# Second and third adjacency sweeps: fewer unsplit tiles, residual subtraction shared between GpSimd and VectorE through PSUM, deeper split ring, new SBUF overlay

A Trainium2 kernel in raw Bass, reviewed for correctness before it was run.

## The reference

~~~python
import numpy as np
import jax
import jax.numpy as jnp
def _softmax(x, axis=-1):
    return jax.nn.softmax(x, axis=axis)
def _gelu(x):
    return jax.nn.gelu(x, approximate=True)
def _silu(x):
    return jax.nn.silu(x)
def _sigmoid(x):
    return jax.nn.sigmoid(x)
def _layernorm(x, axis=-1, eps=1e-05):
    m = jnp.mean(x, axis=axis, keepdims=True)
    v = jnp.var(x, axis=axis, keepdims=True)
    return (x - m) / jnp.sqrt(v + eps)
def _scatter_add(tgt, idx, src, axis=0):
    return tgt.at[idx].add(src)
def _segment_sum(src, seg, n):
    return jax.ops.segment_sum(src, seg, n)
kernel_name = 'mk_adj_preln_d2_adj_r2_643c5d'
def setup_inputs(seed: int=0):
    np.random.seed(seed)
    _w = jnp.asarray
    def _rec_inputs():
        import jax
        import jax.numpy as jnp
        _gk = jax.random.key(seed)
        x = -0.000929 + 1 * jax.random.normal(jax.random.fold_in(_gk, 1), (4096, 128), jnp.float32)
        _w = (1.0 + jnp.arange(4096, dtype=jnp.float32)) ** (-0.5)
        _w = _w / _w.mean()
        _pij = jnp.clip(0.00195312 * _w[:, None] * _w[None, :], 0.0, 1.0)
        _a = jax.random.uniform(jax.random.fold_in(_gk, 2), (4096, 4096)) < _pij
        _a = jnp.logical_or(_a, jnp.eye(4096, dtype=bool))
        _af = _a.astype(jnp.float32)
        _af = _af * jax.random.uniform(jax.random.fold_in(_gk, 3), (4096, 4096), jnp.float32, 0.05, 1)
        adj = _af
        return (x, adj)
    x, adj = _rec_inputs()
    def _L0_gnn_setup():
        import jax, jax.numpy as jnp
        import numpy as np
        N, E, D = (4096, 4096, 128)
        key = jax.random.key(seed)
        k1, k2 = jax.random.split(key)
        X = jax.random.normal(k1, (N, D), dtype=jnp.float32)
        H = jax.random.uniform(k2, (N, E), dtype=jnp.float32)
        return {'X': X, 'H': H}
    _L0_gnn_all = _L0_gnn_setup()
    _L0_gnn_in = {k: v for k, v in _L0_gnn_all.items() if k in ()}
    del _L0_gnn_all
    def _L1_gnn_setup():
        import jax, jax.numpy as jnp
        import numpy as np
        N = 8192
        U = 128
        AVG_DEGREE = 32
        key = jax.random.key(seed)
        kx, ka, kw = jax.random.split(key, 3)
        x = jax.random.normal(kx, (N, U), dtype=jnp.float32)
        adj = (jax.random.uniform(ka, (N, N)) < AVG_DEGREE / N).astype(jnp.float32)
        W = jax.random.normal(kw, (U, U), dtype=jnp.float32) * 0.05
        b = jnp.zeros((U,), dtype=jnp.float32)
        return {'x': x, 'adj': adj, 'W': W, 'b': b}
    _L1_gnn_all = _L1_gnn_setup()
    _L1_gnn_in = {k: v for k, v in _L1_gnn_all.items() if k in ('W', 'b')}
    del _L1_gnn_all
    return {'x': x, 'adj': adj, 'L1_gnn_W': _L1_gnn_in['W'], 'L1_gnn_b': _L1_gnn_in['b']}
def reference(x, adj, L1_gnn_W, L1_gnn_b):
    import jax
    import jax.numpy as jnp
    def _L0_gnn_ref(X, H):
        import jax, jax.numpy as jnp
        import numpy as np
        N, E, D = (4096, 4096, 128)
        msg = jnp.matmul(H.T, X)
        inv_deg = 1.0 / H.sum(axis=0)
        inv_deg = jnp.where(jnp.isinf(inv_deg), 0.0, inv_deg)
        return msg * inv_deg[:, None]
    def _L1_gnn_ref(x, adj, W, b):
        import jax, jax.numpy as jnp
        import numpy as np
        N = 8192
        U = 128
        AVG_DEGREE = 32
        adj = jax.lax.stop_gradient(adj)
        neigh1 = adj @ x
        x1 = jax.nn.swish(neigh1 @ W + b)
        neigh2 = adj @ x1
        x2 = jax.nn.swish(neigh2 @ W + b)
        return x2
    h = jnp.maximum(_layernorm(x, axis=-1), 0.0)
    x = x + _L0_gnn_ref(h, adj)
    h = jnp.maximum(_layernorm(x, axis=-1), 0.0)
    x = x + _L1_gnn_ref(h, adj, L1_gnn_W, L1_gnn_b)
    return x
_drawn_inputs = setup_inputs
def setup_inputs(seed=0):
    import zlib
    import numpy as np
    out = dict(_drawn_inputs(seed))
    spreads = {'L1_gnn_b': (0.0, 0.1)}
    factors = {}
    for name, (base, spread) in spreads.items():
        noise = np.random.default_rng([zlib.crc32(name.encode()), seed]).standard_normal(out[name].shape)
        drawn = base * np.exp(spread * noise) if base else spread * noise
        out[name] = jnp.asarray(drawn.astype(out[name].dtype))
    for name, factor in factors.items():
        out[name] = (out[name] * factor).astype(out[name].dtype)
    return out
~~~

## The kernel before

This version passed the check below.

~~~python
import concourse.bass as bass
from concourse import mybir
from contextlib import ExitStack
P = 128
N = 4096
NT = N // P
EPS = 1e-5
FLT_MAX = 3.4028234663852886e38
QUARTERS = 4
QC = N // QUARTERS
PAIRS = NT // 2
RAW1 = 5
RISE = 14
RING1 = 5
HEAD = ((0, 4), (4, 16), (16, 32))
WHOLE1 = (0, 1, 4, 7, 10, 13, 15)
WHOLE1_LAST = (0, 1, 4, 7, 10, 12, 13, 14, 15)
WHOLE1_FIRST = (0, 1, 2, 3, 4, 5, 7, 10, 13, 15)
LATE_ROWS = (2, 3, 5)
SPLIT_ROWS = (6, 8, 9, 11, 12, 14) + LATE_ROWS
SB = 32
BC = QC // (P // SB)
GROUP = 512
GB = GROUP // SB
GROUPS = N // GROUP
UC = 2
QU = 4
QT = QU * UC
WHOLE3 = (0, 3, 6, 9, 12, 15)
SPLIT3 = tuple(j for j in range(QUARTERS * QU) if j not in WHOLE3)
RAW3 = 4
TURN = 5
RING3 = 3
ORDER = (0, 1, 2, 3, 4, 5, 6, 7, 7, 6, 0, 1, 2, 3, 4, 5)
FIRST = ((0, 0), (0, 1), (0, 2), (1, 0), (1, 1), (1, 2), (0, 3), (1, 3))
PIECES = FIRST + tuple((n, q) for n in range(2, 2 * GROUPS) for q in range(QUARTERS))
SWEEP2 = GROUPS * QUARTERS
UNITS3 = QU * len(PIECES)
EARLY3 = (60, 61, 62, 63)
AHEAD3 = (1, 2)
PIECE0_SP, PIECE0_ACT = (53, 55), (53, 56)
KEPT = range(SWEEP2, SWEEP2 + RAW3)
STORE_AT = (47, 55, 63)
SP_BLOCKS, ACT_BLOCKS = (0, 1), (2, 3)
def build(nc, x_in, adj, w_in, b_in, out):
    f32, f32r = mybir.dt.float32, mybir.dt.float32r
    ALU, ACT = mybir.AluOpType, mybir.ActivationFunctionType
    adj_rows = adj.rearrange("(q p m) c -> p q m c", p=P, m=QT)
    adj_blocks = adj.rearrange("(t p) c -> p t c", p=SB)
    x_nodes = x_in.rearrange("(q p m) d -> p q m d", p=P, m=QT)
    out_nodes = out.rearrange("(q p m) d -> p q m d", p=P, m=QT)
    ctx = ExitStack()
    with ctx:
        def sb(name, shape, dt=f32, into=ctx):
            return into.enter_context(nc.sbuf_tensor(name, shape, dt))
        def ps(name, shape):
            return ctx.enter_context(nc.psum_tensor(name, shape, f32))
        def sem(name):
            return ctx.enter_context(nc.semaphore(name))
        x = sb("x", [P, NT, P])
        ident = sb("ident", [P, P])
        w = sb("w", [P, P])
        bias = sb("bias", [P, P])
        ones = sb("ones", [P, 2])
        consts = sb("consts", [P, 3])
        f2_hi = sb("f2_hi", [P, UC * len(SPLIT3), P], f32r)
        f2_lo = sb("f2_lo", [P, UC * len(SPLIT3), P], f32r)
        f2_w = sb("f2_w", [P, UC * len(WHOLE3), P])
        stats = sb("stats", [P, 16, 6])
        mv = sb("mv", [P, NT, 2])
        norm = sb("norm", [P, 4, NT])
        deg, inv_deg = sb("deg", [P, QT]), sb("inv_deg", [P, QT])
        sweep1, sweep2 = ExitStack(), ExitStack()
        a_hi = sb("a_hi", [P, RING1, QC], f32r, into=sweep1)
        a_lo = sb("a_lo", [P, RING1, QC], f32r, into=sweep1)
        h_hi = sb("h_hi", [P, 2 * len(SPLIT_ROWS), P], f32r, into=sweep1)
        h_lo = sb("h_lo", [P, 2 * len(SPLIT_ROWS), P], f32r, into=sweep1)
        raw1 = sb("raw1", [P, RAW1, 2, QC], into=sweep1)
        h = sb("h", [P, NT, P], into=sweep1)
        msgT = sb("msgT", [P, QC], into=sweep1)
        degs = sb("degs", [P, QC], into=sweep1)
        u = sb("u", [P, QT, P], into=sweep1)
        sweep1.close()
        raw3 = {n: sb(f"raw3_{n}", [P, GB, BC], into=sweep2) for n in (1, 2)}
        at_hi = sb("at_hi", [P, RING3, UC, GROUP], f32r, into=sweep2)
        at_lo = sb("at_lo", [P, RING3, UC, GROUP], f32r, into=sweep2)
        spare = sb("spare", [P, 512], into=sweep2)
        raw3[3] = sb("raw3_3", [P, GB, BC], into=sweep2)
        f3_hi = sb("f3_hi", [P, UC * len(SPLIT3), P], f32r, into=sweep2)
        f3_lo = sb("f3_lo", [P, UC * len(SPLIT3), P], f32r, into=sweep2)
        f3_w = sb("f3_w", [P, UC * len(WHOLE3), P], into=sweep2)
        nT = sb("nT", [P, 2, QC], into=sweep2)
        zs = sb("zs", [P, 2, QT, P], into=sweep2)
        gap = sb("gap", [P, 5 * 512], into=sweep2)
        raw3[0] = sb("raw3_0", [P, GB, BC], into=sweep2)
        turned = sb("turned", [P, TURN, UC, GROUP], into=sweep2)
        sweep2.close()
        m_ps = ps("m_ps", [P, QC])
        dg = ps("dg", [P, 2, QC])
        tp = ps("tp", [P, 2, 512])
        x_loaded = [sem(f"x_loaded{b}") for b in range(len(HEAD))]
        w_loaded, b_loaded = sem("w_loaded"), sem("b_loaded")
        consts_set, consts_ready = sem("consts_set"), sem("consts_ready")
        raw1_loaded = [sem(f"raw1_loaded{n}") for n in range(RAW1)]
        mv_ready = sem("mv_ready")
        norm_ready = sem("norm_ready")
        h_ready = sem("h_ready")
        h_lo_ready = sem("h_lo_ready")
        late_rounded = sem("late_rounded")
        hi1_done, lo1_done = sem("hi1_done"), sem("lo1_done")
        deg_added = sem("deg_added")
        degs_ready = sem("degs_ready")
        main1_done, rest1_done = sem("main1_done"), sem("rest1_done")
        half_done = sem("half_done")
        msgT_copied = sem("msgT_copied")
        msg_turned = sem("msg_turned")
        inv_ready = sem("inv_ready")
        u_ready = sem("u_ready")
        relu_done = sem("relu_done")
        h2_ready = sem("h2_ready")
        dve_step, act_step, pool_step = sem("dve_step"), sem("act_step"), sem("pool_step")
        raw3_loaded = [sem(f"raw3_loaded{n}") for n in range(RAW3)]
        t3_done = sem("t3_done")
        hi3_done, lo3_done = sem("hi3_done"), sem("lo3_done")
        main3_done, rest3_done = sem("main3_done"), sem("rest3_done")
        n_copied = sem("n_copied")
        xw_done = sem("xw_done")
        z_ready = sem("z_ready")
        x1_split, x1_ready = sem("x1_split"), sem("x1_ready")
        silu_done = sem("silu_done")
        y_ready = sem("y_ready")
        y_out = [sem("y_out0"), sem("y_out1")]
        block = ctx.enter_context(nc.Block())
        def whole1(v):
            return v % PAIRS in {0: WHOLE1_FIRST, QUARTERS - 1: WHOLE1_LAST}.get(v // PAIRS, WHOLE1)
        splits1 = [v for v in range(QUARTERS * PAIRS) if not whole1(v)]
        def split1(v):
            return splits1.index(v)
        def split_before(v):
            return sum(s < v for s in splits1)
        def whole3(unit):
            return PIECES[unit // QU][1] * QU + unit % QU in WHOLE3
        splits3 = [unit for unit in range(UNITS3) if not whole3(unit)]
        def split3(unit):
            return splits3.index(unit)
        def last_unit(n):
            return max(QU * i + QU - 1 for i in range(len(PIECES)) if PIECES[i][0] == n)
        def first_unit(n):
            return min(QU * i for i in range(len(PIECES)) if PIECES[i][0] == n)
        def piece_loads(i):
            return i // RAW3 + (1 if i < SWEEP2 else 0)
        def pair_of(n):
            return n // 2
        def group_after(unit, later):
            ends = [n for n in range(2 * GROUPS) if last_unit(n) == unit - later]
            return ends[0] if ends else None
        def compact(tiles, kind):
            return UC * kind.index(tiles // UC) + tiles % UC
        def split_tiles(q):
            return sum(UC for j in SPLIT3 if j < q * QU)
        def turned_free(eng, unit):
            back = unit - TURN
            if back >= 0:
                if whole3(back):
                    eng.wait_ge(main3_done, back + 1)
                else:
                    eng.wait_ge(lo3_done, split3(back) + 1)
        def raw3_free(eng, i):
            if i in (1, 2):
                eng.wait_ge(main1_done, splits1[-1] + 1)
                eng.wait_ge(lo1_done, 2 * len(splits1))
                eng.wait_ge(rest1_done, len(splits1))
            elif i == 3:
                eng.wait_ge(main1_done, QUARTERS * PAIRS - 2)
                eng.wait_ge(deg_added, QUARTERS * PAIRS - 2)
            elif i >= RAW3:
                eng.wait_ge(t3_done, QU * (i - RAW3 + 1))
        def load3(eng, i, blocks):
            n, q = PIECES[i]
            rows = slice(ORDER[n] * GB, (ORDER[n] + 1) * GB)
            raw3_free(eng, i)
            for b in blocks:
                eng.dma_start(raw3[i % RAW3][b * SB:(b + 1) * SB],
                              adj_blocks[:, rows, q * QC + b * BC:q * QC + (b + 1) * BC])\
                   .then_inc(raw3_loaded[i % RAW3], 16)
        def parts(r):
            return (0, 1) if r == GROUPS - 1 else (0,)
        def tiles(r, part):
            n = QT // len(parts(r))
            return slice(part * n, (part + 1) * n)
        def store(eng, r, part):
            q, m = ORDER[2 * r] // 2, tiles(r, part)
            eng.wait_ge(y_ready, r - QUARTERS + part + 1)
            eng.dma_start(out_nodes[:, q, m], zs[:, r % 2, m]).then_inc(y_out[r % 2], 16)
        def turned_nodes(dst, half=None):
            nodes = slice(0, P) if half is None else slice(half * P // 2, (half + 1) * P // 2)
            return dst.rearrange("d (m p) -> d m p", p=P)[:, :, nodes]
        def natural(src):
            return src.rearrange("d (p m) -> d m p", m=QT)
        @block.sync
        def _(sp):
            def load1(v):
                q, k = v // PAIRS, v % PAIRS
                if v >= RAW1:
                    back = v - RAW1
                    sp.wait_ge(deg_added, back + 1)
                    if whole1(back):
                        sp.wait_ge(main1_done, back + 1)
                    else:
                        sp.wait_ge(lo1_done, 2 * split1(back) + 2)
                rows, m = 2 * k // QT, 2 * k % QT
                sp.dma_start(raw1[:, v % RAW1], adj_rows[:, rows, m:m + 2, q * QC:(q + 1) * QC])\
                  .then_inc(raw1_loaded[v % RAW1], 16)
            def load_nodes(b, q, m0, m1):
                sp.dma_start(x[:, q * QT + m0:q * QT + m1], x_nodes[:, q, m0:m1]).then_inc(x_loaded[b], 16)
            load_nodes(0, 0, 0, QT // 2)
            load1(0)
            load_nodes(1, 0, QT // 2, QT)
            load_nodes(1, 1, 0, QT)
            load1(1)
            load1(2)
            load_nodes(2, 2, 0, QT)
            load_nodes(2, 3, 0, QT)
            for v in range(3, QUARTERS * PAIRS):
                load1(v)
                if v in PIECE0_SP:
                    load3(sp, 0, SP_BLOCKS[PIECE0_SP.index(v):][:1])
            for i in range(1, len(PIECES)):
                if i not in KEPT:
                    load3(sp, i, SP_BLOCKS)
                if i in STORE_AT:
                    store(sp, GROUPS // 2 + STORE_AT.index(i), 0)
            store(sp, GROUPS - 1, 0)
            for r in (0, 1):
                sp.wait_ge(y_out[r], 16 * sum(len(parts(n)) for n in range(QUARTERS + r, GROUPS, 2)))
        @block.tensor
        def _(pe):
            def main1(v, half):
                q, k = v // PAIRS, v % PAIRS
                cols = slice(half * 512, (half + 1) * 512)
                acc = m_ps[:, cols]
                if half == 0:
                    pe.wait_ge(raw1_loaded[v % RAW1], 16 * (v // RAW1 + 1))
                    if whole1(v):
                        pe.wait_ge(h_ready, 2 * k + 2)
                    else:
                        pe.wait_ge(h_lo_ready, SPLIT_ROWS.index(k) + 1)
                if k == 0 and q > 0:
                    pe.wait_ge(msgT_copied, 2 * (q - 1) + half + 1)
                for i in range(2):
                    first = k == 0 and i == 0
                    if whole1(v):
                        last = k == PAIRS - 1 and i == 1 and whole1(v - 1)
                        mm = pe.matmul(acc, h[:, 2 * k + i], raw1[:, v % RAW1, i, cols], start=first, stop=last)
                    else:
                        r, s = 2 * SPLIT_ROWS.index(k) + i, 2 * split1(v) + i
                        if half == 0:
                            pe.wait_ge(hi1_done, s + 1)
                        pe.matmul(acc, h_hi[:, r], a_hi[:, s % RING1, cols], start=first, stop=False)
                        mm = pe.matmul(acc, h_lo[:, r], a_hi[:, s % RING1, cols], start=False, stop=False)
                if half == 1:
                    mm.then_inc(main1_done, 1)
                elif k == PAIRS - 1 and whole1(v - 1):
                    mm.then_inc(half_done, 1)
            def rest1(v, half):
                k = v % PAIRS
                cols = slice(half * 512, (half + 1) * 512)
                for i in range(2):
                    r, s = 2 * SPLIT_ROWS.index(k) + i, 2 * split1(v) + i
                    if half == 0:
                        pe.wait_ge(lo1_done, s + 1)
                    mm = pe.matmul(m_ps[:, cols], h_hi[:, r], a_lo[:, s % RING1, cols], start=False,
                                   stop=k == PAIRS - 2 and i == 1)
                if half == 0 and k == PAIRS - 2:
                    mm.then_inc(half_done, 1)
                if half == 1:
                    mm.then_inc(rest1_done, 1)
            def pair1(v):
                before = v % PAIRS > 0 and not whole1(v - 1)
                if v % PAIRS == PAIRS - 1:
                    for half in range(2):
                        main1(v, half)
                        if before:
                            rest1(v - 1, half)
                else:
                    main1(v, 0)
                    main1(v, 1)
                    if before:
                        rest1(v - 1, 0)
                        rest1(v - 1, 1)
            def turn_message(q, part):
                if part == 0:
                    pe.wait_ge(degs_ready, q + 1)
                    pe.wait_ge(u_ready, 2 * q)
                    for m in range(QT):
                        mm = pe.matmul(tp[:, 1, m:m + 1], degs[:, m * P:(m + 1) * P],
                                       ones[:, 0:1], start=True, stop=True)
                    mm.then_inc(msg_turned, 1)
                    pe.wait_ge(msgT_copied, 2 * q + 2)
                else:
                    pe.wait_ge(inv_ready, q + 1)
                for m in range(QT // 2):
                    t = part * (QT // 2) + m
                    mm = pe.transpose(tp[:, part, m * P:(m + 1) * P], msgT[:, t * P:(t + 1) * P], ident[:, :])
                mm.then_inc(msg_turned, 1)
            def main3(unit):
                n, q = PIECES[unit // QU]
                j = q * QU + unit % QU
                f_hi, f_lo, f_w = (f2_hi, f2_lo, f2_w) if n < GROUPS else (f3_hi, f3_lo, f3_w)
                acc = dg[:, 0, (n % 2) * 512:(n % 2 + 1) * 512]
                first = unit == first_unit(n)
                if first and n < 2:
                    pe.wait_ge(degs_ready, QUARTERS)
                elif first:
                    pe.wait_ge(n_copied, n - 1)
                if n == 0 and unit % QU == 0:
                    pe.wait_ge(h2_ready, q + 1)
                if n == GROUPS and unit % QU == 0:
                    pe.wait_ge(x1_ready, q + 1)
                if whole3(unit):
                    pe.wait_ge(t3_done, unit + 1)
                    for c in range(UC):
                        mm = pe.matmul(acc, f_w[:, UC * WHOLE3.index(j) + c], turned[:, unit % TURN, c],
                                       start=first and c == 0, stop=False)
                else:
                    s, r = split3(unit) % RING3, UC * SPLIT3.index(j)
                    pe.wait_ge(hi3_done, split3(unit) + 1)
                    for c in range(UC):
                        pe.matmul(acc, f_hi[:, r + c], at_hi[:, s, c], start=first and c == 0, stop=False)
                        mm = pe.matmul(acc, f_lo[:, r + c], at_hi[:, s, c], start=False, stop=False)
                mm.then_inc(main3_done, 1)
            def rest3(unit):
                n, q = PIECES[unit // QU]
                s, r = split3(unit) % RING3, UC * SPLIT3.index(q * QU + unit % QU)
                f_hi = f2_hi if n < GROUPS else f3_hi
                pe.wait_ge(lo3_done, split3(unit) + 1)
                for c in range(UC):
                    mm = pe.matmul(dg[:, 0, (n % 2) * 512:(n % 2 + 1) * 512], f_hi[:, r + c], at_lo[:, s, c],
                                   start=False, stop=unit + 1 == last_unit(n) and c == UC - 1)
                mm.then_inc(rest3_done, 1)
            def xw(r):
                pe.wait_ge(n_copied, 2 * r + 2)
                pe.wait_ge(z_ready, r)
                for part in parts(r):
                    for m in range(QT)[tiles(r, part)]:
                        mm = pe.matmul(m_ps[:, m * P:(m + 1) * P], nT[:, r % 2, m * P:(m + 1) * P], w[:, :],
                                       start=True, stop=True)
                    mm.then_inc(xw_done, 1)
            pe.wait_ge(consts_ready, 1)
            for _ in range(RISE):
                pe.matmul(tp[:, 0, 0:P], ident[:, :], ident[:, :], start=True, stop=True)
            for v in range(QUARTERS * PAIRS):
                pair1(v)
                if v >= PAIRS and v % PAIRS == 2:
                    turn_message(v // PAIRS - 1, 0)
                if v >= PAIRS and v % PAIRS == 9:
                    turn_message(v // PAIRS - 1, 1)
            pe.wait_ge(w_loaded, 16)
            for unit in range(UNITS3):
                main3(unit)
                if unit > 0 and not whole3(unit - 1):
                    rest3(unit - 1)
                if unit == 1:
                    turn_message(QUARTERS - 1, 0)
                if unit == 7:
                    turn_message(QUARTERS - 1, 1)
                ended = group_after(unit, 4)
                if ended is not None and ended % 2 == 1:
                    xw(pair_of(ended))
            xw(GROUPS - 1)
        @block.scalar
        def _(act):
            act.dma_start(w[:, :], w_in).then_inc(w_loaded, 16)
            act.dma_start(bias[:, :], b_in.rearrange("(a d) -> a d", a=1).to_broadcast([P, P])).then_inc(b_loaded, 16)
            def relu(dst, src, t):
                return act.activation(dst, src, ACT.Relu, bias=norm[:, 3, t:t + 1], scale=norm[:, 2, t:t + 1])
            def norm_rows(k):
                for b in range(len(HEAD)):
                    if HEAD[b][0] == 2 * k:
                        act.wait_ge(norm_ready, b + 1)
                for t in (2 * k, 2 * k + 1):
                    if k in splits1:
                        relu(h_hi[:, 2 * SPLIT_ROWS.index(k) + t % 2], x[:, t], t)
                    relu(h[:, t], x[:, t], t).then_inc(h_ready, 1)
            def round_late(k):
                r = 2 * SPLIT_ROWS.index(k)
                act.wait_ge(h_ready, 2 * k + 2)
                act.activation(h_hi[:, r:r + 2], h[:, 2 * k:2 * k + 2], ACT.Copy).then_inc(late_rounded, 1)
            def hi1(v):
                act.wait_ge(raw1_loaded[v % RAW1], 16 * (v // RAW1 + 1))
                for i in range(2):
                    s = 2 * split1(v) + i
                    if s >= RING1:
                        act.wait_ge(main1_done, splits1[(s - RING1) // 2] + 1)
                        act.wait_ge(lo1_done, s - RING1 + 1)
                    act.activation(a_hi[:, s % RING1], raw1[:, v % RAW1, i], ACT.Copy).then_inc(hi1_done, 1)
            def copy_message(q):
                act.wait_ge(msg_turned, 3 * q)
                act.wait_ge(half_done, q + 1)
                act.activation(turned_nodes(msgT[:, :], 0), natural(m_ps[:, 0:512]), ACT.Copy).then_inc(msgT_copied, 1)
                act.wait_ge(main1_done, (q + 1) * PAIRS)
                act.wait_ge(rest1_done, split_before((q + 1) * PAIRS))
                act.activation(turned_nodes(msgT[:, :], 1), natural(m_ps[:, 512:1024]), ACT.Copy).then_inc(msgT_copied, 1)
            def relu2(q):
                act.wait_ge(norm_ready, len(HEAD) + q + 1)
                act.wait_ge(h2_ready, q)
                for m in range(QT):
                    t = q * QT + m
                    if t // UC in SPLIT3:
                        relu(f2_hi[:, compact(t, SPLIT3)], x[:, t], t)
                        ins = relu(u[:, compact(t, SPLIT3) - split_tiles(q)], x[:, t], t)
                    else:
                        ins = relu(f2_w[:, compact(t, WHOLE3)], x[:, t], t)
                ins.then_inc(relu_done, 1)
            def hi3(unit):
                s = split3(unit)
                act.wait_ge(t3_done, unit + 1)
                if s == 0:
                    act.wait_ge(main1_done, splits1[-1] + 1)
                    act.wait_ge(rest1_done, len(splits1))
                if s >= RING3:
                    act.wait_ge(main3_done, splits3[s - RING3] + 1)
                    act.wait_ge(lo3_done, s - RING3 + 1)
                act.activation(at_hi[:, s % RING3], turned[:, unit % TURN], ACT.Copy).then_inc(hi3_done, 1)
            def copy_n(n):
                r = pair_of(n)
                act.wait_ge(main3_done, last_unit(n) + 1)
                act.wait_ge(rest3_done, split3(last_unit(n) - 1) + 1)
                act.wait_ge(xw_done, r - 1) if r >= 2 else None
                half = ORDER[n] % 2
                act.activation(turned_nodes(nT[:, r % 2], half),
                               natural(dg[:, 0, (n % 2) * 512:(n % 2 + 1) * 512]), ACT.Copy).then_inc(n_copied, 1)
            def silu(r, part=0):
                z = zs[:, r % 2, tiles(r, part)]
                act.wait_ge(z_ready, r + part + 1)
                act.activation(z, z, ACT.Silu).then_inc(silu_done, 1)
            def x1_hi(r):
                act.wait_ge(silu_done, r + 1)
                for mm in range(QU):
                    j, tiles = r * QU + mm, slice(UC * mm, UC * mm + UC)
                    dst = f3_w if j in WHOLE3 else f3_hi
                    at = UC * (WHOLE3 if j in WHOLE3 else SPLIT3).index(j)
                    ins = act.activation(dst[:, at:at + UC], zs[:, r % 2, tiles], ACT.Copy)
                ins.then_inc(x1_split, 1)
            normed = 0
            for v in splits1:
                while normed < PAIRS and normed < v + 3:
                    norm_rows(normed)
                    normed += 1
                if v == splits1[split_before(PAIRS)]:
                    for late in LATE_ROWS:
                        round_late(late)
                if v >= PAIRS and v == splits1[split_before(v // PAIRS * PAIRS)]:
                    copy_message(v // PAIRS - 1)
                hi1(v)
                if v >= 2 * PAIRS and v == splits1[split_before(v // PAIRS * PAIRS)]:
                    relu2(v // PAIRS - 2)
                if v in PIECE0_ACT:
                    load3(act, 0, ACT_BLOCKS[PIECE0_ACT.index(v):][:1])
            load3(act, 1, ACT_BLOCKS)
            load3(act, 2, ACT_BLOCKS)
            for unit in AHEAD3:
                hi3(unit)
            relu2(QUARTERS - 2)
            copy_message(QUARTERS - 1)
            for unit in range(UNITS3):
                if not whole3(unit) and unit not in AHEAD3:
                    hi3(unit)
                i = unit // QU + RAW3 - 1
                if unit == 1:
                    load3(act, 3, ACT_BLOCKS)
                if unit % QU == 0 and RAW3 <= i < len(PIECES) and i not in KEPT:
                    load3(act, i, ACT_BLOCKS)
                if unit == 17:
                    relu2(QUARTERS - 1)
                ended = group_after(unit, 4)
                if ended is not None:
                    copy_n(ended)
                ended = group_after(unit, 9)
                if ended is not None and ended % 2 == 1:
                    silu(pair_of(ended))
                    if ended < GROUPS:
                        x1_hi(pair_of(ended))
            copy_n(2 * GROUPS - 1)
            for part in parts(GROUPS - 1):
                silu(GROUPS - 1, part)
            store(act, GROUPS - 1, 1)
        @block.vector
        def _(dve):
            count = [0]
            def step(ins):
                count[0] += 1
                ins.then_inc(dve_step, 1)
                dve.wait_ge(dve_step, count[0])
            def statistics(src, tiles, ready):
                dve.wait_ge(mv_ready, ready)
                for n, t in enumerate(tiles):
                    ins = dve.bn_stats(stats[:, n, :], src[:, t])
                step(ins)
                for n, t in enumerate(tiles):
                    ins = dve.bn_aggr(mv[:, t, :], stats[:, n, :])
                return ins
            def head(b):
                dve.wait_ge(x_loaded[b], 16 if b == 0 else 32)
                statistics(x, range(*HEAD[b]), b).then_inc(mv_ready, 1)
            def add_degrees(v):
                src = raw1[:, v % RAW1]
                dve.wait_ge(raw1_loaded[v % RAW1], 16 * (v // RAW1 + 1))
                if v % PAIRS == 0:
                    if v > 0:
                        dve.wait_ge(degs_ready, v // PAIRS)
                    dve.tensor_copy(dg[:, :, :], src).then_inc(deg_added, 1)
                else:
                    dve.wait_ge(deg_added, v)
                    dve.tensor_tensor(dg[:, :, :], src, dg[:, :, :], ALU.add).then_inc(deg_added, 1)
            def sum_degrees(q):
                dve.wait_ge(deg_added, (q + 1) * PAIRS)
                dve.wait_ge(msg_turned, 3 * q)
                total = turned_nodes(degs[:, :])
                step(dve.tensor_copy(total, natural(dg[:, 0, :])))
                dve.tensor_tensor(total, natural(dg[:, 1, :]), total, ALU.add).then_inc(degs_ready, 1)
            def invert(q):
                total, inv, finite = (tp[:, 1, n * QT:(n + 1) * QT] for n in range(3))
                clamped = deg[:, :]
                dve.wait_ge(msg_turned, 3 * q + 1)
                step(dve.reciprocal(inv, total))
                step(dve.tensor_scalar(clamped, inv, -FLT_MAX, FLT_MAX, ALU.max, ALU.min))
                step(dve.tensor_tensor(finite, inv, clamped, ALU.is_equal))
                dve.tensor_tensor(inv_deg[:, :], clamped, finite, ALU.mult).then_inc(inv_ready, 1)
            def add_message(q, part):
                dve.wait_ge(msg_turned, 3 * q + 2 + part)
                dve.wait_ge(inv_ready, q + 1)
                for m in range(QT // 2):
                    k = part * (QT // 2) + m
                    row = x[:, q * QT + k, :]
                    ins = dve.scalar_tensor_tensor(out=row, in0=tp[:, part, m * P:(m + 1) * P],
                                                   scalar=inv_deg[:, k:k + 1], in1=row, op0=ALU.mult, op1=ALU.add)
                ins.then_inc(u_ready, 1)
            def node_statistics(q, part):
                dve.wait_ge(u_ready, 2 * q + part + 1)
                k = q * QT + part * (QT // 2)
                ins = statistics(x, range(k, k + QT // 2), len(HEAD) + q)
                if part == 1:
                    ins.then_inc(mv_ready, 1)
            def turn3(unit):
                i, m = unit // QU, unit % QU * UC
                if unit % QU == 0:
                    dve.wait_ge(raw3_loaded[i % RAW3], 16 * (P // SB) * piece_loads(i))
                turned_free(dve, unit)
                src = raw3[i % RAW3].rearrange("p t (c m) -> p m t c", m=QT)[:, m:m + UC]
                dst = turned[:, unit % TURN].rearrange("p m (t r) -> p m t r", r=SB)
                dve.transpose(dst, src).then_inc(t3_done, 1)
            def add_bias(r, part=0):
                m = tiles(r, part)
                dve.wait_ge(xw_done, r + part + 1)
                if r == 0:
                    dve.wait_ge(b_loaded, 16)
                if 2 <= r < QUARTERS + 2:
                    dve.wait_ge(x1_ready, r - 1)
                elif r >= QUARTERS + 2:
                    dve.wait_ge(y_out[r % 2], 16)
                dve.tensor_tensor(zs[:, r % 2, m], m_ps[:, :].rearrange("p (t d) -> p t d", d=P)[:, m],
                                  bias[:, :].rearrange("p (a d) -> p a d", a=1)
                                  .to_broadcast([P, QT // len(parts(r)), P]), ALU.add).then_inc(z_ready, 1)
            def residual(r, part=0):
                q, m = ORDER[2 * r] // 2, tiles(r, part)
                y = zs[:, r % 2, m]
                dve.wait_ge(silu_done, r + part + 1)
                dve.tensor_tensor(y, y, x[:, q * QT:(q + 1) * QT][:, m], ALU.add).then_inc(y_ready, 1)
            head(0)
            head(1)
            for v in range(QUARTERS * PAIRS):
                add_degrees(v)
                if v == 0:
                    head(2)
                q, k = v // PAIRS - 1, v % PAIRS
                if q >= 0:
                    if k == 7:
                        invert(q)
                    if k == 8:
                        add_message(q, 0)
                    if k == 9:
                        node_statistics(q, 0)
                    if k == 12:
                        add_message(q, 1)
                    if k == 13:
                        node_statistics(q, 1)
                if k == PAIRS - 1:
                    sum_degrees(q + 1)
                if v in EARLY3:
                    turn3(EARLY3.index(v))
            last = QUARTERS - 1
            for unit in range(len(EARLY3), UNITS3):
                turn3(unit)
                if unit == 7:
                    invert(last)
                if unit == 8:
                    add_message(last, 0)
                if unit == 9:
                    node_statistics(last, 0)
                if unit == 12:
                    add_message(last, 1)
                if unit == 13:
                    node_statistics(last, 1)
                ended = group_after(unit, 9)
                if ended is not None and ended % 2 == 1:
                    add_bias(pair_of(ended))
                ended = group_after(unit, 14)
                if ended is not None and ended % 2 == 1 and ended >= GROUPS:
                    residual(pair_of(ended))
            for part in parts(GROUPS - 1):
                add_bias(GROUPS - 1, part)
            for part in parts(GROUPS - 1):
                residual(GROUPS - 1, part)
        @block.gpsimd
        def _(pool):
            for n, value in enumerate((EPS, -1.0, -0.5)):
                pool.memset(consts[:, n:n + 1], value)
            pool.memset(ones[:, :], 1.0)
            pool.memset(ident[:, :], 0.0).then_inc(consts_set, 1)
            pool.wait_ge(consts_set, 1)
            pool.affine_select(out=ident[:, :], in_=ident[:, :], compare_op=ALU.not_equal, fill=1.0,
                               base=0, pattern=[[-1, P]], channel_multiplier=1).then_inc(consts_ready, 1)
            def scale_shift(lo, hi, n):
                eps, minus, power = (consts[:, m:m + 1].to_broadcast([P, hi - lo]) for m in range(3))
                pool.wait_ge(mv_ready, n + 1)
                pool.tensor_tensor(norm[:, 0, lo:hi], mv[:, lo:hi, 1], eps, ALU.add)
                pool.tensor_tensor(norm[:, 1, lo:hi], mv[:, lo:hi, 0], minus, ALU.mult).then_inc(pool_step, 1)
                pool.wait_ge(pool_step, 2 * n + 1)
                pool.tensor_tensor(norm[:, 2, lo:hi], norm[:, 0, lo:hi], power, ALU.pow).then_inc(pool_step, 1)
                pool.wait_ge(pool_step, 2 * n + 2)
                pool.tensor_tensor(norm[:, 3, lo:hi], norm[:, 1, lo:hi], norm[:, 2, lo:hi], ALU.mult)\
                    .then_inc(norm_ready, 1)
            def lo_h(k):
                r = 2 * SPLIT_ROWS.index(k)
                pool.wait_ge(h_ready, 2 * k + 2)
                if k in LATE_ROWS:
                    pool.wait_ge(late_rounded, LATE_ROWS.index(k) + 1)
                pool.tensor_tensor(h_lo[:, r:r + 2], h[:, 2 * k:2 * k + 2], h_hi[:, r:r + 2].bitcast(f32),
                                   ALU.subtract).then_inc(h_lo_ready, 1)
            def lo1(v):
                for i in range(2):
                    s = 2 * split1(v) + i
                    pool.wait_ge(hi1_done, s + 1)
                    if s >= RING1:
                        pool.wait_ge(rest1_done, (s - RING1) // 2 + 1)
                    pool.tensor_tensor(a_lo[:, s % RING1], raw1[:, v % RAW1, i], a_hi[:, s % RING1].bitcast(f32),
                                       ALU.subtract).then_inc(lo1_done, 1)
            def lo_h2(q):
                tiles = slice(split_tiles(q), split_tiles(q + 1))
                pool.wait_ge(relu_done, q + 1)
                pool.tensor_tensor(f2_lo[:, tiles], u[:, 0:split_tiles(q + 1) - split_tiles(q)],
                                   f2_hi[:, tiles].bitcast(f32), ALU.subtract).then_inc(h2_ready, 1)
            def lo3(unit):
                s = split3(unit)
                pool.wait_ge(hi3_done, s + 1)
                if s >= RING3:
                    pool.wait_ge(rest3_done, s - RING3 + 1)
                pool.tensor_tensor(at_lo[:, s % RING3], turned[:, unit % TURN], at_hi[:, s % RING3].bitcast(f32),
                                   ALU.subtract).then_inc(lo3_done, 1)
            def lo_x1(r):
                pool.wait_ge(x1_split, r + 1)
                split = [mm for mm in range(QU) if r * QU + mm in SPLIT3]
                for mm in split:
                    at = UC * SPLIT3.index(r * QU + mm)
                    ins = pool.tensor_tensor(f3_lo[:, at:at + UC], zs[:, r % 2, UC * mm:UC * mm + UC],
                                             f3_hi[:, at:at + UC].bitcast(f32), ALU.subtract)
                ins.then_inc(x1_ready, 1)
            for b, (lo, hi) in enumerate(HEAD):
                scale_shift(lo, hi, b)
            for v in splits1:
                q, k = v // PAIRS, v % PAIRS
                if q == 0:
                    lo_h(k)
                if v == splits1[split_before(PAIRS)]:
                    for late in LATE_ROWS:
                        lo_h(late)
                lo1(v)
                if q >= 1 and k == 14:
                    scale_shift((q - 1) * QT, q * QT, len(HEAD) + q - 1)
                if q >= 2 and k == 3:
                    lo_h2(q - 2)
            scale_shift((QUARTERS - 2) * QT, (QUARTERS - 1) * QT, len(HEAD) + QUARTERS - 2)
            for unit in AHEAD3:
                lo3(unit)
            lo_h2(QUARTERS - 2)
            for unit in range(UNITS3):
                if not whole3(unit) and unit not in AHEAD3:
                    lo3(unit)
                if unit == 15:
                    scale_shift((QUARTERS - 1) * QT, NT, len(HEAD) + QUARTERS - 1)
                if unit == 18:
                    lo_h2(QUARTERS - 1)
                ended = group_after(unit, 10)
                if ended is not None and ended % 2 == 1 and ended < GROUPS:
                    lo_x1(pair_of(ended))
_INS = ["x", "adj", "L1_gnn_W", "L1_gnn_b"]
def kernel(**inputs):
    import numpy as _np
    import concourse.bacc as _bacc
    from concourse import mybir as _mybir
    from concourse.bass_utils import run_bass_kernel_spmd as _run
    nc = _bacc.Bacc("TRN2", target_bir_lowering=False, num_devices=1)
    arrays, args = {}, []
    for name in _INS:
        a = _np.ascontiguousarray(inputs[name])
        arrays[f"in_{name}_dram"] = a
        args.append(nc.dram_tensor(f"in_{name}_dram", a.shape, _mybir.dt.from_np(a.dtype), kind="ExternalInput").ap())
    args.append(nc.dram_tensor("out_dram", (N, P), _mybir.dt.float32, kind="ExternalOutput").ap())
    build(nc, *args)
    r = _run(nc, [arrays], core_ids=[0])
    return r.results[0]["out_dram"]
~~~

## The change

The change cuts the units multiplied in plain fp32 from six to four per column group, so more tiles go through the f32r high/low split. To carry the extra residual subtractions, VectorE takes two per even group and three per odd group, transposing those tiles into the freed `dg[:, 1, :]` half of PSUM and subtracting three units later. The other residuals stay on GpSimd, and `lo3_done` becomes `lo3_pool` and `lo3_dve`. The split ring grows to four slots, and `w` and `bias` move into the second overlay to make room.

~~~diff
--- before.py
+++ after.py
@@ -25,13 +25,15 @@
 GROUPS = N // GROUP
 UC = 2
 QU = 4
 QT = QU * UC
-WHOLE3 = (0, 3, 6, 9, 12, 15)
+WHOLE3 = (0, 5, 10, 15)
+DVE_EVEN, DVE_ODD = (3, 13), (3, 8, 13)
+DVE_LAG = 3
 SPLIT3 = tuple(j for j in range(QUARTERS * QU) if j not in WHOLE3)
 RAW3 = 4
 TURN = 5
-RING3 = 3
+RING3 = 4
 ORDER = (0, 1, 2, 3, 4, 5, 6, 7, 7, 6, 0, 1, 2, 3, 4, 5)
 FIRST = ((0, 0), (0, 1), (0, 2), (1, 0), (1, 1), (1, 2), (0, 3), (1, 3))
 PIECES = FIRST + tuple((n, q) for n in range(2, 2 * GROUPS) for q in range(QUARTERS))
 SWEEP2 = GROUPS * QUARTERS
@@ -58,10 +60,8 @@
         def sem(name):
             return ctx.enter_context(nc.semaphore(name))
         x = sb("x", [P, NT, P])
         ident = sb("ident", [P, P])
-        w = sb("w", [P, P])
-        bias = sb("bias", [P, P])
         ones = sb("ones", [P, 2])
         consts = sb("consts", [P, 3])
         f2_hi = sb("f2_hi", [P, UC * len(SPLIT3), P], f32r)
         f2_lo = sb("f2_lo", [P, UC * len(SPLIT3), P], f32r)
@@ -83,16 +83,17 @@
         sweep1.close()
         raw3 = {n: sb(f"raw3_{n}", [P, GB, BC], into=sweep2) for n in (1, 2)}
         at_hi = sb("at_hi", [P, RING3, UC, GROUP], f32r, into=sweep2)
         at_lo = sb("at_lo", [P, RING3, UC, GROUP], f32r, into=sweep2)
-        spare = sb("spare", [P, 512], into=sweep2)
-        raw3[3] = sb("raw3_3", [P, GB, BC], into=sweep2)
         f3_hi = sb("f3_hi", [P, UC * len(SPLIT3), P], f32r, into=sweep2)
         f3_lo = sb("f3_lo", [P, UC * len(SPLIT3), P], f32r, into=sweep2)
+        w = sb("w", [P, P], into=sweep2)
+        bias = sb("bias", [P, P], into=sweep2)
+        spare = sb("spare", [P, 256], into=sweep2)
+        raw3[3] = sb("raw3_3", [P, GB, BC], into=sweep2)
         f3_w = sb("f3_w", [P, UC * len(WHOLE3), P], into=sweep2)
         nT = sb("nT", [P, 2, QC], into=sweep2)
         zs = sb("zs", [P, 2, QT, P], into=sweep2)
-        gap = sb("gap", [P, 5 * 512], into=sweep2)
         raw3[0] = sb("raw3_0", [P, GB, BC], into=sweep2)
         turned = sb("turned", [P, TURN, UC, GROUP], into=sweep2)
         sweep2.close()
         m_ps = ps("m_ps", [P, QC])
@@ -120,9 +121,10 @@
         h2_ready = sem("h2_ready")
         dve_step, act_step, pool_step = sem("dve_step"), sem("act_step"), sem("pool_step")
         raw3_loaded = [sem(f"raw3_loaded{n}") for n in range(RAW3)]
         t3_done = sem("t3_done")
-        hi3_done, lo3_done = sem("hi3_done"), sem("lo3_done")
+        hi3_done = sem("hi3_done")
+        lo3_pool, lo3_dve = sem("lo3_pool"), sem("lo3_dve")
         main3_done, rest3_done = sem("main3_done"), sem("rest3_done")
         n_copied = sem("n_copied")
         xw_done = sem("xw_done")
         z_ready = sem("z_ready")
@@ -142,8 +144,28 @@
             return PIECES[unit // QU][1] * QU + unit % QU in WHOLE3
         splits3 = [unit for unit in range(UNITS3) if not whole3(unit)]
         def split3(unit):
             return splits3.index(unit)
+        def by_dve(unit):
+            n, q = PIECES[unit // QU]
+            return q * QU + unit % QU in (DVE_ODD if n % 2 else DVE_EVEN)
+        def wait_lo3(eng, unit):
+            mine = [s for s in splits3 if by_dve(s) == by_dve(unit)]
+            eng.wait_ge(lo3_dve if by_dve(unit) else lo3_pool, mine.index(unit) + 1)
+        def lo3(eng, unit):
+            s = split3(unit)
+            eng.wait_ge(hi3_done, s + 1)
+            if s == RING3 - 1:
+                eng.wait_ge(main1_done, QUARTERS * PAIRS - 3)
+                eng.wait_ge(deg_added, QUARTERS * PAIRS - 3)
+            if s >= RING3:
+                eng.wait_ge(rest3_done, s - RING3 + 1)
+            return eng.tensor_tensor(at_lo[:, s % RING3], turned_tile(unit), at_hi[:, s % RING3].bitcast(f32),
+                                     ALU.subtract)
+        def turned_tile(unit):
+            if by_dve(unit):
+                return dg[:, 1, :].rearrange("p (m r) -> p m r", m=UC)
+            return turned[:, unit % TURN]
         def last_unit(n):
             return max(QU * i + QU - 1 for i in range(len(PIECES)) if PIECES[i][0] == n)
         def first_unit(n):
             return min(QU * i for i in range(len(PIECES)) if PIECES[i][0] == n)
@@ -159,21 +181,27 @@
         def split_tiles(q):
             return sum(UC for j in SPLIT3 if j < q * QU)
         def turned_free(eng, unit):
             back = unit - TURN
-            if back >= 0:
+            if by_dve(unit):
+                earlier = [s for s in splits3 if by_dve(s) and s < unit]
+                if earlier:
+                    wait_lo3(eng, earlier[-1])
+                else:
+                    eng.wait_ge(degs_ready, QUARTERS)
+            elif back >= 0:
                 if whole3(back):
                     eng.wait_ge(main3_done, back + 1)
                 else:
-                    eng.wait_ge(lo3_done, split3(back) + 1)
+                    wait_lo3(eng, back)
         def raw3_free(eng, i):
             if i in (1, 2):
                 eng.wait_ge(main1_done, splits1[-1] + 1)
                 eng.wait_ge(lo1_done, 2 * len(splits1))
                 eng.wait_ge(rest1_done, len(splits1))
             elif i == 3:
-                eng.wait_ge(main1_done, QUARTERS * PAIRS - 2)
-                eng.wait_ge(deg_added, QUARTERS * PAIRS - 2)
+                eng.wait_ge(main1_done, QUARTERS * PAIRS - 4)
+                eng.wait_ge(deg_added, QUARTERS * PAIRS - 4)
             elif i >= RAW3:
                 eng.wait_ge(t3_done, QU * (i - RAW3 + 1))
         def load3(eng, i, blocks):
             n, q = PIECES[i]
@@ -332,16 +360,18 @@
             def rest3(unit):
                 n, q = PIECES[unit // QU]
                 s, r = split3(unit) % RING3, UC * SPLIT3.index(q * QU + unit % QU)
                 f_hi = f2_hi if n < GROUPS else f3_hi
-                pe.wait_ge(lo3_done, split3(unit) + 1)
+                wait_lo3(pe, unit)
                 for c in range(UC):
                     mm = pe.matmul(dg[:, 0, (n % 2) * 512:(n % 2 + 1) * 512], f_hi[:, r + c], at_lo[:, s, c],
                                    start=False, stop=unit + 1 == last_unit(n) and c == UC - 1)
                 mm.then_inc(rest3_done, 1)
             def xw(r):
                 pe.wait_ge(n_copied, 2 * r + 2)
                 pe.wait_ge(z_ready, r)
+                if r == 0:
+                    pe.wait_ge(w_loaded, 16)
                 for part in parts(r):
                     for m in range(QT)[tiles(r, part)]:
                         mm = pe.matmul(m_ps[:, m * P:(m + 1) * P], nT[:, r % 2, m * P:(m + 1) * P], w[:, :],
                                        start=True, stop=True)
@@ -354,9 +384,8 @@
                 if v >= PAIRS and v % PAIRS == 2:
                     turn_message(v // PAIRS - 1, 0)
                 if v >= PAIRS and v % PAIRS == 9:
                     turn_message(v // PAIRS - 1, 1)
-            pe.wait_ge(w_loaded, 16)
             for unit in range(UNITS3):
                 main3(unit)
                 if unit > 0 and not whole3(unit - 1):
                     rest3(unit - 1)
@@ -369,10 +398,8 @@
                     xw(pair_of(ended))
             xw(GROUPS - 1)
         @block.scalar
         def _(act):
-            act.dma_start(w[:, :], w_in).then_inc(w_loaded, 16)
-            act.dma_start(bias[:, :], b_in.rearrange("(a d) -> a d", a=1).to_broadcast([P, P])).then_inc(b_loaded, 16)
             def relu(dst, src, t):
                 return act.activation(dst, src, ACT.Relu, bias=norm[:, 3, t:t + 1], scale=norm[:, 2, t:t + 1])
             def norm_rows(k):
                 for b in range(len(HEAD)):
@@ -419,10 +446,10 @@
                     act.wait_ge(main1_done, splits1[-1] + 1)
                     act.wait_ge(rest1_done, len(splits1))
                 if s >= RING3:
                     act.wait_ge(main3_done, splits3[s - RING3] + 1)
-                    act.wait_ge(lo3_done, s - RING3 + 1)
-                act.activation(at_hi[:, s % RING3], turned[:, unit % TURN], ACT.Copy).then_inc(hi3_done, 1)
+                    wait_lo3(act, splits3[s - RING3])
+                act.activation(at_hi[:, s % RING3], turned_tile(unit), ACT.Copy).then_inc(hi3_done, 1)
             def copy_n(n):
                 r = pair_of(n)
                 act.wait_ge(main3_done, last_unit(n) + 1)
                 act.wait_ge(rest3_done, split3(last_unit(n) - 1) + 1)
@@ -470,8 +497,12 @@
                 if unit == 1:
                     load3(act, 3, ACT_BLOCKS)
                 if unit % QU == 0 and RAW3 <= i < len(PIECES) and i not in KEPT:
                     load3(act, i, ACT_BLOCKS)
+                if unit == 7:
+                    act.dma_start(w[:, :], w_in).then_inc(w_loaded, 16)
+                    act.dma_start(bias[:, :], b_in.rearrange("(a d) -> a d", a=1).to_broadcast([P, P]))\
+                       .then_inc(b_loaded, 16)
                 if unit == 17:
                     relu2(QUARTERS - 1)
                 ended = group_after(unit, 4)
                 if ended is not None:
@@ -547,9 +578,9 @@
                 if unit % QU == 0:
                     dve.wait_ge(raw3_loaded[i % RAW3], 16 * (P // SB) * piece_loads(i))
                 turned_free(dve, unit)
                 src = raw3[i % RAW3].rearrange("p t (c m) -> p m t c", m=QT)[:, m:m + UC]
-                dst = turned[:, unit % TURN].rearrange("p m (t r) -> p m t r", r=SB)
+                dst = turned_tile(unit).rearrange("p m (t r) -> p m t r", r=SB)
                 dve.transpose(dst, src).then_inc(t3_done, 1)
             def add_bias(r, part=0):
                 m = tiles(r, part)
                 dve.wait_ge(xw_done, r + part + 1)
@@ -601,8 +632,10 @@
                 if unit == 12:
                     add_message(last, 1)
                 if unit == 13:
                     node_statistics(last, 1)
+                if by_dve(unit - DVE_LAG):
+                    lo3(dve, unit - DVE_LAG).then_inc(lo3_dve, 1)
                 ended = group_after(unit, 9)
                 if ended is not None and ended % 2 == 1:
                     add_bias(pair_of(ended))
                 ended = group_after(unit, 14)
@@ -650,15 +683,8 @@
                 tiles = slice(split_tiles(q), split_tiles(q + 1))
                 pool.wait_ge(relu_done, q + 1)
                 pool.tensor_tensor(f2_lo[:, tiles], u[:, 0:split_tiles(q + 1) - split_tiles(q)],
                                    f2_hi[:, tiles].bitcast(f32), ALU.subtract).then_inc(h2_ready, 1)
-            def lo3(unit):
-                s = split3(unit)
-                pool.wait_ge(hi3_done, s + 1)
-                if s >= RING3:
-                    pool.wait_ge(rest3_done, s - RING3 + 1)
-                pool.tensor_tensor(at_lo[:, s % RING3], turned[:, unit % TURN], at_hi[:, s % RING3].bitcast(f32),
-                                   ALU.subtract).then_inc(lo3_done, 1)
             def lo_x1(r):
                 pool.wait_ge(x1_split, r + 1)
                 split = [mm for mm in range(QU) if r * QU + mm in SPLIT3]
                 for mm in split:
@@ -681,13 +707,13 @@
                 if q >= 2 and k == 3:
                     lo_h2(q - 2)
             scale_shift((QUARTERS - 2) * QT, (QUARTERS - 1) * QT, len(HEAD) + QUARTERS - 2)
             for unit in AHEAD3:
-                lo3(unit)
+                lo3(pool, unit).then_inc(lo3_pool, 1)
             lo_h2(QUARTERS - 2)
             for unit in range(UNITS3):
-                if not whole3(unit) and unit not in AHEAD3:
-                    lo3(unit)
+                if not whole3(unit) and not by_dve(unit) and unit not in AHEAD3:
+                    lo3(pool, unit).then_inc(lo3_pool, 1)
                 if unit == 15:
                     scale_shift((QUARTERS - 1) * QT, NT, len(HEAD) + QUARTERS - 1)
                 if unit == 18:
                     lo_h2(QUARTERS - 1)
~~~

## The check

The check is the build for the chip, then a run in the instruction-level simulator with its race detector on. The run must end, and the outputs must be finite and agree with the reference within bounds. The ways it can end:

A. it passes
B. a data race: two accesses to the same memory (SBUF, PSUM or DRAM) that nothing orders, a PSUM bank conflict among them
C. a semaphore race: a wait that different increments can meet, or an increment or clear that is not ordered with a wait and can change what the wait sees
D. deadlock or hang: instructions wait on each other for ever, whether the build finds the cycle, the simulator stops, or the run times out
E. NaN or inf turns up in an output or on the way
F. wrong values: finite, but they differ from the reference by more than the check allows
G. a read of memory that was never written or still holds another tile's data, or an access out of bounds
H. the build refuses the kernel: no space, an operand or instruction that the hardware rules do not allow, or a check of the builder such as low-precision accumulation
I. the chip stops the program with an error

## The review, before the run

**Residual producers against waits (least trust).** `rest3(unit)` runs for every split unit and calls `wait_lo3(pe, unit)`. For a VectorE unit that wait is on `lo3_dve` at the unit's rank among VectorE units.

- Even groups have two such units (j = 3, 13) and odd groups three (3, 8, 13). Eight groups of each give 16 + 24 = 40, so the last wait asks for 40.
- VectorE issues its share only in `for unit in range(len(EARLY3), UNITS3)`, through `if by_dve(unit - DVE_LAG): lo3(dve, unit - DVE_LAG)`.
- `UNITS3` is 256, so `unit - 3` runs from 1 to 252.
- Unit 253 is in `PIECES[63] = (15, 3)` with j = 3·4 + 1 = 13. Group 15 is odd and 13 is in `DVE_ODD`, so `by_dve(253)` is true. It would be issued at loop index 256, which does not exist.
- Nothing after the loop drains the lag; only `add_bias` and `residual` follow. GpSimd skips the unit through `not by_dve(unit)`.

So `lo3_dve` stops at 39. TensorE finishes `main3(254)`, enters `rest3(253)` and waits for 40. ScalarE then waits in `copy_n(15)`, VectorE in `add_bias(7, 0)` on `xw_done`, and SP on `y_ready`. No remaining instruction can raise the semaphore.

**Earlier VectorE units.** The closest pair is 25 and 29. `lo3(25)` is issued at index 28, before `turn3(29)` waits for it. The first, unit 3, is turned at v = 63 after `sum_degrees(3)` and waits `degs_ready` ≥ 4; its subtraction comes at index 6. No earlier cycle found.

**PSUM `dg[:, 1, :]`.** VectorE writes it, `hi3` reads it after `t3_done`, and `lo3` reads it after `hi3_done`. The next transpose waits for the previous `lo3_dve`. TensorE accumulates only in `dg[:, 0]`, which is other banks. The subtraction has one PSUM input, within the limit in the Trainium skill's PSUM page, and the transpose writes 4-byte elements.

**`turned` slots.** A unit whose `unit - 5` is a VectorE unit last shared its slot with `unit - 10` or earlier. Unit 40's slot was last used by unit 30. `turn3(39)` already waited for `lo3(34)` on GpSimd, which follows `lo3(30)`. Unit 30's slot was last used by whole unit 10, closed by the `lo3(23)` wait in `turn3(28)`. Safe.

**Overlay offsets (bytes in the overlay).**
- `raw1` starts at 59392. `at_lo` is 49152–65536, so slot 2 (57344–61440) already overlaps `raw1` slot 0, while the explicit guard is only at `s == RING3 - 1`, slot 3. Slot 2 is first written for unit 3 by VectorE. Its `hi3_done` wait follows ScalarE's `copy_message(3)`, which waited `main1_done` ≥ 64, and VectorE's own `deg_added` ≥ 64 wait in `sum_degrees(3)` covers `add_degrees(60)`. Safe.
- `raw3_3` (92160–108544) covers `raw1` slot 4, last used by v = 59, and `h` tiles 0–15. Counts of 60 are right. The GpSimd reads for v = 59 are covered by the `lo1_done` wait of piece 1 on both issuing queues.
- `w` and `bias` lie in `raw1` slot 3 (v = 63). Their DMAs follow `hi3(7)` and `copy_message(3)`, so TensorE and VectorE have finished reading it. Readers wait `w_loaded` and `b_loaded`.
- `nT` slot 1 lies over `msgT`, `zs` over `degs` and `u`. Writers follow `main3_done` ≥ 48, `xw_done`, and the `h2_ready` ≥ 4 that `main3(24)` needs. Safe.

**Split rings.** `hi3` waits for `main3_done` and the residual four splits back; `lo3` waits for `rest3_done`. Both match four slots.

**Space.** The overlay remains 165888 bytes and the base is about 46.8 KB, together about 212.7 KB against about 212,800 bytes. Tight, but it fits.

**Numerics.** More tiles use the existing three-product split; no concern. The output dtype of `at_lo` is unchanged.

Chances: A 4, B 4, C 1, D 85, E 0, F 1, G 1, H 4, I 0.

Forecast: D

## The result

The version deadlocked.

~~~text
DeadlockException: Deadlock detected!
simulate(): machine quiescent with 21 timeline(s) still parked — deadlock:
  core 0 I-3107: parked on DeviceAcquire { device: Engine { engine: PE, component: WAIT_STAGE }, role: OTHER, parts: DeviceParts { mask: 65535, mode: 0 } }
  core 0 I-3107: parked on SemWait { wait: SyncWait { sync_type: semaphore, id: 140, ant_name: Some("lo3_dve"), wait_mode: sem_ge_imm, wait_value: Some(40), wait_reg: None }, receive_overhead_ns: 29 }
  core 0 I-3108: parked on DeviceAcquire { device: Engine { engine: PE, component: WAIT_STAGE }, role: OTHER, parts: DeviceParts { mask: 65535, mode: 0 } }
  core 0 I-3110: parked on DeviceAcquire { device: Engine { engine: PE, component: WAIT_STAGE }, role: OTHER, parts: DeviceParts { mask: 65535, mode: 0 } }
  core 0 I-3111: parked on DeviceAcquire { device: Engine { engine: PE, component: WAIT_STAGE }, role: OTHER, parts: DeviceParts { mask: 65535, mode: 0 } }
  core 0 I-3113: parked on DeviceAcquire { device: Engine { engine: PE, component: WAIT_STAGE }, role: OTHER, parts: DeviceParts { mask: 65535, mode: 0 } }
  core 0 I-3114: parked on DeviceAcquire { device: Engine { engine: PE, component: WAIT_STAGE }, role: OTHER, parts: DeviceParts { mask: 65535, mode: 0 } }
  core 0 I-3116: parked on DeviceAcquire { device: Engine { engine: PE, component: WAIT_STAGE }, role: OTHER, parts: DeviceParts { mask: 65535, mode: 0 } }
  core 0 I-430: parked on SemWait { wait: SyncWait { sync_type: semaphore, id: 149, ant_name: Some("y_ready"), wait_mode: sem_ge_imm, wait_value: Some(4), wait_reg: None }, receive_overhead_ns: 0 }
  core 0 I-4515: parked on SemWait { wait: SyncWait { sync_type: semaphore, id: 141, ant_name: Some("main3_done"), wait_mode: sem_ge_imm, wait_value: Some(256), wait_reg: None }, receive_overhead_ns: 4 }
  core 0 I-5692: parked on SemWait { wait: SyncWait { sync_type: semaphore, id: 144, ant_name: Some("xw_done"), wait_mode: sem_ge_imm, wait_value: Some(8), wait_reg: None }, receive_overhead_ns: 11 }
  core 0 I-6456: parked on SemWait { wait: SyncWait { sync_type: semaphore, id: 96, ant_name: Some("barrier_Pool_Activation_PE_DVE_SP_gather"), wait_mode: sem_ge_imm, wait_value: Some(4), wait_reg: None }, receive_overhead_ns: 8 }
  Core 0: PE is stuck at I-3107 (Matmult, kernel.py:366): lo3_dve (Sem140) is 39 and must be >= 40. Everything found on this core that adds to it has run; DVE I-5681 (TensorTensor, kernel.py:162) is the last in program order.
[cut]
~~~

## The repair

A later version passed the same check. Against the failing version:

~~~diff
--- before.py
+++ after.py
@@ -641,6 +641,9 @@
                 ended = group_after(unit, 14)
                 if ended is not None and ended % 2 == 1 and ended >= GROUPS:
                     residual(pair_of(ended))
+            for unit in range(UNITS3 - DVE_LAG, UNITS3):
+                if by_dve(unit):
+                    lo3(dve, unit).then_inc(lo3_dve, 1)
             for part in parts(GROUPS - 1):
                 add_bias(GROUPS - 1, part)
             for part in parts(GROUPS - 1):
~~~

## Why

**The fault.** VectorE issues its share of the residual subtractions three units late, and nothing drains that lag when the loop ends:

`for unit in range(len(EARLY3), UNITS3):`
`if by_dve(unit - DVE_LAG):`
`lo3(dve, unit - DVE_LAG).then_inc(lo3_dve, 1)`

`PIECES` has 8 + 14 · 4 = 64 entries, so `UNITS3` is 256. The loop index runs from 4 to 255, and `unit - DVE_LAG` runs from 1 to 252. A VectorE unit among the last three, 253 to 255, never gets its subtraction.

There is one. `PIECES[63]` is (15, 3), so units 252 to 255 have j = 12, 13, 14, 15. Group 15 is odd and `DVE_ODD` contains 13, so `by_dve(253)` is true. GpSimd skips the unit because of `not by_dve(unit)`.

**The count.** Eight even groups have two VectorE units each and eight odd groups have three, 16 + 24 = 40. Unit 253 is the last of the 40 in unit order, so `wait_lo3(pe, 253)` asks for `mine.index(unit) + 1` = 40. The loop gives 39. The last one issued is unit 248 (j = 8 of group 15), at index 251. The tool reports these numbers: "lo3_dve (Sem140) is 39 and must be >= 40", with everything that adds to it already run.

**Order of events.**
- On TensorE the code order is `main3(254)`, `rest3(253)`, `main3(255)`. `rest3(253)` waits for 40 and blocks `main3(255)`. `rest3` is TensorE's only user of `wait_lo3`.
- On ScalarE the final `copy_n(15)` waits for `main3_done` 256, which `main3(255)` would supply.
- On VectorE the loop has ended. `add_bias(7, 0)` waits for `xw_done` 8, and `xw(7)` comes after `main3(255)` on TensorE.
- On SP the final `store(sp, GROUPS - 1, 0)` waits for `y_ready` 4, which VectorE raises only after `add_bias(7, 0)`.

These waits match the values printed: 256, 8 and 4. The root is one missing increment. No instruction in the kernel holds the 40th, so it is not a cycle among existing instructions.

**The repair.** It adds, after the loop:

`for unit in range(UNITS3 - DVE_LAG, UNITS3):`
`if by_dve(unit):`
`lo3(dve, unit).then_inc(lo3_dve, 1)`

The range is 253 to 255, and only 253 satisfies `by_dve`. Its place matters: it stands before `add_bias(GROUPS - 1, part)`. Placed after it, VectorE would wait on `xw_done`, and TensorE would wait on VectorE for `lo3_dve` (not run).

The new instruction can start. It needs `hi3(253)`, which follows `turn3(253)`, and the `rest3` of the split four back. That split is unit 248, whose own `lo3` was issued at index 251.

This is a cure. It raises the semaphore and also writes the residual in `at_lo` that `rest3(253)` multiplies. Removing the wait instead would have left those matmuls reading a ring slot that holds an older unit's residual (not run).

No line of the repair is unrelated. Since the repair changes nothing else and the later version passed, the new overlay, the four-slot ring and the PSUM tile passed the same check unaltered.

**Not settled.** The list of parked timelines is cut. Which engine's instruction waits at the barrier semaphore is not printed.

## On a chip

A chip would be expected to hang too: TensorE would wait for a 40th increment that no instruction of the program makes. This rests on the code and on the Trainium skill's page "Debugging Trainium Hangs", which names unsatisfiable semaphore waits as a cause of kernel hangs; no chip run is shown.

## The review in hindsight

The review was right in letter and in cause. The deciding step was to compare the units that TensorE waits for with the units that the lagged loop reaches: "`UNITS3` is 256, so `unit - 3` runs from 1 to 252", followed by the check that unit 253 has j = 13 in an odd group. It then looked for a drain after the loop and found only `add_bias` and `residual`, and it confirmed that GpSimd skips the unit.

The predicted 39 against 40 on TensorE appears in the tool's message. The message does not name `copy_n(15)` or `add_bias(7, 0)`, but its waits on `main3_done` 256, `xw_done` 8 and `y_ready` 4 are the ones that the predicted places on ScalarE, VectorE and SP would show. The places it closed as safe (overlay offsets, `turned` slots, ring depth, space) are consistent with the later version passing, since the repair leaves them alone. No real flaw shows.

## What to carry to other kernels

When work is issued some trips late inside a loop, list the items that fall in the last trips and look for a drain after the loop. Count the increments the producer really issues against the largest wait value; here 39 stood against 40, and only the last of the 40 units was lost. When one semaphore is split between two producers, check that each item has exactly one issuer at both ends of the range. A drain must also stand before any wait in the same engine that depends, through another engine, on the drained work.
